# A change to a kernel

A Trainium2 kernel in Tile. Each change is traced through the code before it is run; then its result is given, and at the end why.

## The inputs

From the reference program:

~~~python
kernel_name = 'mk_conv_preact_d2_conv_nhwc192_68cd6d'
~~~

The reference program's inputs, by name, type and shape:

~~~text
x: float32 [8, 96, 96, 192]
L0_conv_W_in: float32 [192, 384]
L0_conv_b_in: float32 [384]
L0_conv_conv_w: float32 [384, 1, 3, 3]
L0_conv_ln_g: float32 [384]
L0_conv_ln_b: float32 [384]
L0_conv_W_out: float32 [384, 192]
L0_conv_b_out: float32 [192]
L1_conv_dw_kernel: float32 [7, 7, 1, 192]
L1_conv_dw_bias: float32 [192]
L1_conv_ln_gamma: float32 [192]
L1_conv_ln_beta: float32 [192]
L1_conv_w0: float32 [192, 768]
L1_conv_b0: float32 [768]
L1_conv_w1: float32 [768, 192]
L1_conv_b1: float32 [192]
L1_conv_gamma: float32 [192]
~~~

## The kernel

This version passes the check below. Parts that the changes do not touch are left out, as marked.

~~~python
from contextlib import ExitStack
import concourse.bass as bass
import concourse.tile as tile
from concourse import mybir
from concourse.masks import make_identity
from concourse._compat import with_exitstack
F32 = mybir.dt.float32
AF = mybir.ActivationFunctionType
ALU = mybir.AluOpType
AX = mybir.AxisListType
PSUM = bass.MemoryType.PSUM
DRAM = bass.MemoryType.DRAM
GROUPS = 32
GN_EPS = 1e-5
DECAY = 0.6
GAIN = 0.4
LN0_EPS = 1e-5
LN1_EPS = 1e-6
def rsqrt_eps(nc, pool, out, var, eps, neg_half, tag):
    rows, n = out.shape
    t = pool.tile([rows, n], F32, tag=tag, name=tag)
    nc.vector.tensor_scalar(t, var, eps, None, ALU.add)
    nc.gpsimd.tensor_tensor(out, t, neg_half[:rows, :n], ALU.pow)
def norm_steps(nc, pool, psum, tag, st, avg, count, neg_half, at_once):
# ... lines 25 to 27 left out
    rb = pool.tile([128, 2], F32, tag="gn_rb", name="gn_rb")
    t = {}
    def bank():
        return psum.tile([128, 512], F32, tag=tag, name="gn_ps")
    def means():
        ms = pool.tile([rows, 128], F32, tag="gn_ms", name="gn_ms")
        nc.vector.memset(ms[:, n:], 0.0)
        nc.vector.tensor_reduce(ms[:, :n], sv[:, :, :, 1], AX.X, ALU.add)
        ps = bank()
        nc.tensor.matmul(ps[:, :n], avg, ms[:, :n], start=True, stop=True)
        nc.tensor.matmul(ps[:, n : n + 1], ms, avg[:, 0:1], start=True, stop=True)
        t["ps"] = ps
    def take_means():
        ps = t["ps"]
        t["gm"] = gm = pool.tile([rows, n], F32, tag="gn_gm", name="gn_gm")
        nc.vector.tensor_scalar(gm, ps[:rows, :n], 1.0 / sub, None, ALU.mult)
        t["mean"] = mean = pool.tile([128, 1], F32, tag="gn_mean", name="gn_mean")
        nc.vector.tensor_scalar(mean, ps[:, n : n + 1], -1.0 / sub, None, ALU.mult)
    def squares():
        gm = t["gm"]
        d = pool.tile([rows, n, sub], F32, tag="gn_d", name="gn_d", bufs=1)
# ... lines 49 to 55 left out
        ds = pool.tile([rows, 128], F32, tag="gn_ds", name="gn_ds")
# ... lines 57 to 61 left out
    def take_squares():
        ps = t["ps"]
        t["ve"] = ve = pool.tile([128, 1], F32, tag="gn_ve", name="gn_ve")
        nc.vector.tensor_scalar(ve, ps[:, 0:1], 1.0 / sub, GN_EPS, ALU.mult, ALU.add)
    def powers():
        nc.gpsimd.tensor_tensor(rb[:, 0:1], t["ve"], neg_half[:, 0:1], ALU.pow)
    def shift():
        nc.vector.tensor_tensor(rb[:, 1:2], t["mean"], rb[:, 0:1], ALU.mult)
    both = lambda *fs: lambda: [f() for f in fs]
# ... lines 71 to 95 left out
):
    nc = tc.nc
    B, S, _, D = x.shape
    C = W_in.shape[1]
    EXP = w0.shape[1]
    assert x.shape[2] == S and D == 2 * S and C % 128 == 0 and EXP % 128 == 0
    NC = C // 128
    NE = EXP // 128
    GB = min(4, B)
    NG = B // GB
    L = 2 * S - 1
    GS = D // GROUPS
    const = ctx.enter_context(tc.tile_pool(name="const", bufs=1))
    dram = ctx.enter_context(tc.tile_pool(name="dram", bufs=1, space=DRAM))
    RB = 32
    NJ = S // RB
    P_d = dram.tile([NG, C, RB + 2, GB, NJ, S], F32, name="P_d")
    CS = 2 * C // 3
    M_d = [dram.tile([S, n, B, S], F32, name=f"M_{n}") for n in (CS, C - CS)]
    PH = 3
    WV = S // PH
    NH = B // 2
    NV = 2
    WQ = WV // NV
    GC = 2 * GS
    NGC = D // GC
    ROWS = S * PH
    X1_d = [
        dram.tile([NH * ROWS + 1, NGC, NV, GC * WQ], F32, name=f"X1_{hf}") for hf in range(2)
    ]
    Y_d = [dram.tile([ROWS, GROUPS, NH, NV, GS * WQ], F32, name=f"Y_{hf}") for hf in range(2)]
    ZL = 2 * RB + 2
    Z0_d = dram.tile([C, 3, ZL], F32, name="Z0_d")
    ZB_d = dram.tile([RB + 4, C, 3, RB], F32, name="ZB_d")
    HB = 21
    ZO = PH * (HB - 4)
    ZS = ZO + PH * 7
    ZW = 2 * ZS + 64
    Z1_d = dram.tile([D, PH, ZW + 64], F32, name="Z1_d")
    Z2_d = dram.tile([64, D, ZW], F32, name="Z2_d")
    ident = const.tile([128, 128], F32, name="ident")
    make_identity(nc, ident)
    neg_half = const.tile([128, 64], F32, name="neg_half")
    nc.vector.memset(neg_half, -0.5)
    CC = 4
# ... lines 141 to 145 left out
    SQ = 1.0 - DECAY * DECAY
    KAPPA = 1.0 / (0.25 * GAIN * SQ)
    ab_pool = ExitStack()
    mp = ab_pool.enter_context(tc.tile_pool(name="ab_const", bufs=1))
    mix = mp.tile([128, NJ, 128], F32, name="mix")
    zero = mp.tile([128, GB, S], F32, name="zero")
    nc.gpsimd.memset(zero, 0.0)
    nc.gpsimd.memset(mix, 0.0)
    dec = mp.tile([S, S], F32, name="dec")
    nc.vector.memset(dec, DECAY)
    nc.vector.memset(dec[:, 0:1], 0.0)
    up = mp.tile([S, S], F32, name="up")
    down = mp.tile([S, S], F32, name="down")
# ... lines 159 to 167 left out
    WA = 8
    DH = D - 128
# ... lines 170 to 175 left out
    with ExitStack() as ph:
        cp = ph.enter_context(tc.tile_pool(name="a_const", bufs=1))
        xp = ph.enter_context(tc.tile_pool(name="a_x", bufs=6))
        sp = ph.enter_context(tc.tile_pool(name="a_small", bufs=2))
        tp = ph.enter_context(tc.tile_pool(name="a_t", bufs=2))
        op = ph.enter_context(tc.tile_pool(name="a_out", bufs=2))
        zp = ph.enter_context(tc.tile_pool(name="zprep", bufs=1))
        ps_t = ph.enter_context(tc.tile_pool(name="a_ps_t", bufs=2, space=PSUM))
        ps_m = ph.enter_context(tc.tile_pool(name="a_ps_m", bufs=2 * NC, space=PSUM))
        avg = cp.tile([S, 128], F32, name="avg")
        nc.vector.memset(avg, 1.0 / S)
        win = cp.tile([128, 3, C], F32, name="win")
        for p, k, c in spans:
            nc.scalar.dma_start(win[p, k], W_in[c])
        bin_ = cp.tile([128, NC], F32, name="bin_")
        with nc.allow_non_contiguous_dma(reason="one bias per partition"):
            nc.scalar.dma_start(bin_, b_in.rearrange("(m p) -> p m", p=128))
        member = cp.tile([128, 2, GROUPS, GS], F32, name="member")
# ... lines 194 to 199 left out
        k0 = zp.tile([128, NC, 3, 3], F32, name="k0")
        k1 = zp.tile([49, D], F32, name="k1")
        z0 = zp.tile([128, NC, 3, ZL], F32, name="z0")
        z1 = zp.tile([S, 2, PH, ZW + 64], F32, name="z1")
        k1t = zp.tile([S, 2, 7, 7], F32, name="k1t")
        pad = zp.tile([S, D * WV // S], F32, name="pad")
        def load_kernels():
            for z in (z0, z1, pad):
                nc.gpsimd.memset(z, 0.0)
            nc.sync.dma_start(
                k0.rearrange("p m a b -> p m (a b)"),
                conv_w.rearrange("(m p) o a b -> p m (o a b)", p=128),
            )
            nc.sync.dma_start(k1, dw_kernel.rearrange("a b o c -> (a b) (o c)"))
        def spread_kernels():
# ... lines 215 to 219 left out
            kps = ps_t.tile([128, 512], F32, tag="pt", name="kps")
# ... lines 221 to 236 left out
        def store_kernels():
            nc.sync.dma_start(
                Z0_d.rearrange("(m p) t l -> p m (t l)", p=128),
                z0.rearrange("p m t l -> p m (t l)"),
            )
            nc.sync.dma_start(Z1_d.rearrange("(i c) p l -> c i p l", c=S), z1)
            for x1 in X1_d:
                nc.sync.dma_start(
                    x1[NH * ROWS].rearrange("g a n -> (g a n)").rearrange("(i n) -> i n", i=S),
                    pad,
                )
        NK = RB // WA
        xq = {}
        def load_a(n, j):
            b, k = divmod(n, NK)
            if j == 0:
                xq[n] = xp.tile([S, NJ, WA, D], F32, tag="xq", name=f"xq_{n}")
            w = j * RB + k * WA
            nc.sync.dma_start(xq[n][:, j], x[b, :, w : w + WA, :])
        def stats_a(b):
            st = sp.tile([S, GROUPS, NK, 6], F32, tag="gn_st", name="gn_st")
            def step(k, g):
                nc.vector.bn_stats(
                    st[:, g, k],
                    xq[b * NK + k].rearrange("p j w c -> p (j w) c")[:, :, g * GS : (g + 1) * GS],
                )
            last, rb = norm_steps(nc, sp, ps_t, "pt", st, avg, NJ * WA * GS // 2, neg_half, True)
            cols = sp.tile([128, 3, 2], F32, tag="cols", name="cols")
            held = []
            def spread():
                ps = ps_t.tile([128, 512], F32, tag="pt", name="ps_col")
                for k, lo in enumerate((0, 128, DH)):
                    nc.tensor.matmul(
                        ps[:, 2 * k : 2 * k + 2],
                        memberf[:, lo : lo + 128],
                        rb,
                        start=True,
                        stop=True,
                    )
                held.append(ps)
            def keep():
                nc.vector.tensor_copy(cols.rearrange("p k a -> p (k a)"), held[0][:, 0:6])
            bn = [lambda k=k, g=g: step(k, g) for k in range(NK) for g in range(GROUPS)]
            return bn, last + [spread, keep], cols
        def turn(u, cols, xT, k):
            xw = xq[u // NJ][:, u % NJ].rearrange("p (j i) c -> p j (i c)", i=2)
            pt = ps_t.tile([128, WA // 2, S], F32, tag="pt", name="pt")
            for j in range(WA // 2):
                nc.tensor.transpose(
                    pt[:, j], xw[:, j, k * 128 : (k + 1) * 128], ident[:S, :S]
                )
            sc, bi = cols[:, k, 0:1], cols[:, k, 1:2]
            if k == 1:
                nc.vector.tensor_scalar(xT[:, k], pt, sc, bi, ALU.mult, ALU.add)
            else:
                nc.scalar.activation(xT[:, k], pt, AF.Identity, bias=bi, scale=sc)
        def project_full(xT):
            pms = {}
            for m in range(NC):
                for q in range(2):
                    pms[m, q] = ps_m.tile([128, WA // 2, S], F32, tag="pm", name="pm")
# ... lines 298 to 344 left out
        def zero_edge(i):
            g, m, e = i // (2 * NC), i // 2 % NC, i % 2
            nc.gpsimd.dma_start(
                P_d[g, m * 128 : (m + 1) * 128, RB + e, :, e * (NJ - 1)], zero
            )
        def fill_mix(i):
            for k, (ck, jk) in enumerate(place[i]):
                for n, (cn, jn) in enumerate(place[i]):
                    if ck == cn < CC - 1:
                        nc.vector.tensor_copy(
                            mix[k * RB : (k + 1) * RB, i, n * RB : (n + 1) * RB],
                            down[jk * RB : (jk + 1) * RB, jn * RB : (jn + 1) * RB],
                        )
        def rows_1(p):
            n = -(-(64 - p) // PH)
            src = bass.AP(
                tensor=Z1_d.tensor,
                offset=Z1_d.offset + p * (ZW + 64),
                ap=[[PH * (ZW + 64), D], [PH, n], [1, ZW]],
            )
            nc.sync.dma_start(Z2_d[p::PH].rearrange("r c l -> c r l"), src)
        def rows_0(kh):
            src = bass.AP(
                tensor=Z0_d.tensor,
                offset=Z0_d.offset + kh * ZL + 1,
                ap=[[3 * ZL, C], [1, RB], [1, RB]],
            )
            nc.sync.dma_start(ZB_d[:RB, :, kh].rearrange("r c o -> c r o"), src)
        def rows_edge(i):
            src = bass.AP(
                tensor=Z0_d.tensor,
                offset=Z0_d.offset + (i % 2) * (RB + 1),
                ap=[[3 * ZL, C], [ZL, 3], [1, RB]],
            )
            nc.sync.dma_start(ZB_d[RB + i], src)
        n_t = S // WA
        n_x = B * NK
        rest = {3: spread_kernels, 4: store_kernels}
# ... lines 383 to 390 left out
        with tc.manual_schedule():
# ... lines 392 to 401 left out
            xT = tp.tile([128, 3, WA // 2, S], F32, tag="xT", name="xT")
            for k in range(3):
                turn(0, cols, xT, k)
            for b in range(B):
                more = b + 1 < B
                for t in range(n_t):
# ... lines 408 to 416 left out
                    def ahead(n):
                        if more:
                            for _ in range(n):
                                bn.pop(0)()
                    def end(i):
                        if more:
                            for _ in range(ends.get((t, i), 0)):
                                last.pop(0)()
                    cur = xT
                    if t + 1 < n_t or more:
                        to = cols if t + 1 < n_t else nxt_cols
                        xT = tp.tile([128, 3, WA // 2, S], F32, tag="xT", name="xT")
# ... lines 429 to 432 left out
                    if j == 0:
                        po = op.tile([128, NC, WA, NJ, S], F32, tag="po", name="po")
# ... lines 435 to 447 left out
    NI = len(place)
    by_tile = dict(reuse_waits="tile")
    with ExitStack() as ph:
        bp_ = ph.enter_context(tc.tile_pool(name="b_in", bufs=4, **by_tile))
        wp = ph.enter_context(tc.tile_pool(name="b_work", bufs=6, **by_tile))
        op = ph.enter_context(tc.tile_pool(name="b_out", bufs=3, **by_tile))
        ps_c = ph.enter_context(tc.tile_pool(name="b_ps_c", bufs=1, space=PSUM, **by_tile))
        ps_l = ph.enter_context(tc.tile_pool(name="b_ps_l", bufs=4, space=PSUM, **by_tile))
        ps_a = ph.enter_context(tc.tile_pool(name="b_ps_a", bufs=2, space=PSUM, **by_tile))
        decay = ps_c.tile([128, B, S], F32, name="decay")
# ... lines 458 to 460 left out
        def load_b(k):
            c = slice(k * CC, (k + 1) * CC)
            band = bp_.tile([128, CC, 3, RB], F32, tag="band", name=f"band0_{k}")
            pin = bp_.tile([128, CC, GB, NJ, S], F32, tag="pin", name=f"pin_{k}")
# ... lines 465 to 476 left out
        def conv_b(band, pin, i, last):
            pls = [ps_l.tile([128, GB, S], F32, tag="pl", name="pl") for _ in range(NG)]
# ... lines 479 to 490 left out
            loc = wp.tile([128, NG, GB * S], F32, tag="loc", name="loc")
# ... lines 492 to 497 left out
        def mix_b(loc, last, mo, i):
            for q in range(NG):
                pa = ps_a.tile([128, GB * S], F32, tag="pa", name="pa")
# ... lines 501 to 511 left out
        def scan_down(loc):
            z = wp.tile([128, NG, GB * S], F32, tag="z", name="z")
            zf = z.rearrange("p q n -> p (q n)")
            nc.vector.tensor_tensor_scan(
                zf, decay_f, loc.rearrange("p q n -> p (q n)"), 0.0, ALU.mult, ALU.add
            )
            ends = zf.rearrange("p (b h) -> p b h", h=S)[:, :, S - 1]
            nc.gpsimd.tensor_scalar(ends, ends, 1.0 / SQ, None, ALU.mult)
            return z
        def scan_up(z):
            zr = z.rearrange("p q n -> p (q n)")[:, ::-1]
            nc.vector.tensor_tensor_scan(zr, decay_f, zr, 0.0, ALU.mult, ALU.add)
        def store_steps(mo, o, i, engs=(nc.gpsimd,)):
            m, lo = divmod(o * 2 * CC, CS)
            runs, steps = [], []
# ... lines 527 to 543 left out
        with tc.manual_schedule():
            loads = [load_b(k) for k in range(3)]
            locs, lasts, zs, mos, todo = {}, {}, {}, {}, []
            def add(k, i):
                m = mos[k // 2][:, k % 2, i].rearrange("p q (j n) -> p q j n", j=3)
                z = zs.pop((k, i)).rearrange("p q (n j) -> p q j n", j=3)
                eng = nc.vector if k == n_k - 1 and i else nc.gpsimd
                eng.tensor_tensor(m, m, z, ALU.add)
            up_next = None
            for n in range(NI * (n_k + 1)):
                k, i = divmod(n, NI)
                z = None
                if k < n_k:
                    if i == 0:
# ... lines 558 to 560 left out
                        lasts[k] = wp.tile(
# ... lines 562 to 571 left out
                if k:
                    k -= 1
                    if i == 0 and k % 2 == 0:
                        mos[k // 2] = op.tile(
# ... lines 576 to 591 left out
    cp = ctx.enter_context(tc.tile_pool(name="e_const", bufs=1, **by_tile))
    w0w = cp.tile([128, 2, EXP], F32, name="w0w")
    w1g = cp.tile([128, NE, D], F32, name="w1g")
    b0g = cp.tile([128, NE], F32, name="b0g")
    b1g = cp.tile([128, D], F32, name="b1g")
    NI = D // GC
    dwb = cp.tile([128, NI, GS], F32, name="dwb")
    aff = cp.tile([128, 2, 2], F32, name="aff")
# ... lines 600 to 645 left out
    NT = 3
    HG = HB - 6
    NB = 2 * NT
    KB = HB * PH
    assert (NB - 1) * HG + HB == S
    early = ctx.enter_context(tc.tile_pool(name="d_early", bufs=1, **by_tile))
    s1 = early.tile([128, 2, NH, 2, GROUPS], F32, name="s1")
    todo = [(hf, i) for hf in range(2) for i in range(NI)]
    N1 = NI + 3
    d_pools = [early, None]
    raws, bands, xins, yos = {}, {}, {}, {}
    def load_raw(n, t):
        hf, i = todo[n]
        own = 0 < n < N1 and (n % 2 == 0 or t == NT - 1)
        raw = d_pools[own].tile(
            [128, NH, NV, GC, WQ], F32, tag="raw", name="raw", bufs=4 if own else 2
        )
        raws[n, t] = raw
        row = NGC * NV * GC * WQ
        run = NV * GC * WQ
        x1 = X1_d[hf]
        for g, eng in enumerate((nc.sync, nc.gpsimd)):
            src = bass.AP(
                tensor=x1.tensor,
# ... lines 670 to 675 left out
    def load_band(n):
        i = todo[n][1]
        pool = d_pools[0 if n >= N1 else n % 2]
        bands[n] = band = pool.tile([128, GC, ZW], F32, tag="band", name="band1")
        g = i % 2
        (nc.sync, nc.gpsimd)[g].dma_start(
            band[g * 64 : (g + 1) * 64].rearrange("q c l -> q (c l)"),
            Z2_d[:, i * GC : (i + 1) * GC].rearrange("r c l -> r (c l)"),
        )
    def scale_steps(n):
        hf, i = todo[n]
        steps = []
        def scale(t, k, b):
            if (t, k, b) == (0, 0, 0):
                pool = d_pools[0 if n >= N1 else n % 2]
                xins[n] = pool.tile([128, NT, NH, GC, WV], F32, tag="xin", name="xin")
            c = slice(k * GS, (k + 1) * GS)
            sc, sh = (s1[:, hf, b, e, 2 * i + k : 2 * i + k + 1] for e in range(2))
            to = xins[n][:, t, b, c].rearrange("q c (a v) -> q a c v", a=NV)
            of = raws[n, t][:, b, :, c]
            if n == 1:
                nc.scalar.activation(to, of, AF.Identity, bias=sh, scale=sc)
            else:
                nc.vector.tensor_scalar(to, of, sc, sh, ALU.mult, ALU.add)
        def spread():
            g, band = i % 2, bands[n]
            nc.vector.tensor_copy(
                band[(1 - g) * 64 : (2 - g) * 64], band[g * 64 : (g + 1) * 64]
            )
        for t in range(NT):
            for b in range(NH):
                for k in range(2):
                    steps.append(lambda t=t, k=k, b=b: scale(t, k, b))
        return steps + [spread]
    n_s = PH * NV
    gn_pool = ExitStack()
    gp = gn_pool.enter_context(tc.tile_pool(name="gn", bufs=1, side="right", **by_tile))
    blk = gp.tile([128, 128], F32, name="blk")
    pick = gp.tile([128, NH, 128], F32, name="pick")
    lsc = gp.tile([128, D], F32, name="lsc")
    sts = {}
    def norm_c(hf, bank):
        sub = 2 * n_s
        count = NT * GS * WQ // 2
        sv = sts[hf].rearrange("p n k (e t) -> p n (k e) t", t=3)
        rb = gp.tile([128, 2, GROUPS], F32, tag="gn_rb", name="gn_rb")
        t = {}
        def means():
            ms = gp.tile([128, GROUPS], F32, tag="gn_ms", name="gn_ms")
            nc.vector.tensor_reduce(ms, sv[:, :, :, 1], AX.X, ALU.add)
            t["ps"] = bank()
            nc.tensor.matmul(t["ps"][:, :GROUPS], blk, ms, start=True, stop=True)
        def squares():
            t["gm"] = gm = gp.tile([128, GROUPS], F32, tag="gn_gm", name="gn_gm")
            nc.vector.tensor_scalar(gm, t["ps"][:, :GROUPS], 1.0 / sub, None, ALU.mult)
            d = gp.tile([128, GROUPS, sub], F32, tag="gn_d", name="gn_d")
            nc.vector.tensor_tensor(
                d,
                sv[:, :, :, 1],
                gm.unsqueeze(2).to_broadcast([128, GROUPS, sub]),
                ALU.subtract,
            )
# ... lines 738 to 741 left out
            ds = gp.tile([128, GROUPS], F32, tag="gn_ds", name="gn_ds")
# ... lines 743 to 745 left out
        def powers():
            ve = gp.tile([128, GROUPS], F32, tag="gn_ve", name="gn_ve")
            nc.vector.tensor_scalar(
                ve, t["ps"][:, :GROUPS], 1.0 / sub, GN_EPS, ALU.mult, ALU.add
            )
            nc.gpsimd.tensor_tensor(rb[:, 0], ve, neg_half[:, :GROUPS], ALU.pow)
        def shift():
            nc.vector.scalar_tensor_tensor(
                rb[:, 1], t["gm"], -1.0, rb[:, 0], ALU.mult, ALU.mult
            )
        def spread():
            t["ps"] = ps = bank()
            w = 2 * GROUPS
            for b in range(NH):
                nc.tensor.matmul(
                    ps[:, b * w : (b + 1) * w],
                    pick[:, b],
                    rb.rearrange("p a g -> p (a g)"),
                    start=True,
                    stop=True,
                )
        def keep():
            nc.vector.tensor_copy(
                s1[:, hf].rearrange("p b a g -> p (b a g)"),
                t["ps"][:, : NH * 2 * GROUPS],
            )
        return [means, squares, powers, shift, spread, keep]
    with ExitStack() as ph:
        cp = ph.enter_context(tc.tile_pool(name="c_const", bufs=1, **by_tile))
        xp = ph.enter_context(tc.tile_pool(name="c_x", bufs=2, **by_tile))
        ip = ph.enter_context(tc.tile_pool(name="c_in", bufs=4, **by_tile))
        sp = ph.enter_context(tc.tile_pool(name="c_small", bufs=2, **by_tile))
        ps_s = ph.enter_context(tc.tile_pool(name="c_ps_s", bufs=1, space=PSUM, **by_tile))
        ps_t = ph.enter_context(tc.tile_pool(name="c_ps_t", bufs=3, space=PSUM, **by_tile))
        ps_o = ph.enter_context(tc.tile_pool(name="c_ps_o", bufs=4, space=PSUM, **by_tile))
        NJ3 = 3
        QH = S // NJ3
        wc = cp.tile([128, NC, D + 1], F32, name="wc")
        nc.vector.memset(wc, 1.0 / C)
        cst = cp.tile([128, D], F32, name="cst")
# ... lines 786 to 792 left out
        with tc.tile_pool(name="c_prep", bufs=1, **by_tile) as pp:
            wo = pp.tile([128, NC, D], F32, name="wo")
            nc.sync.dma_start(wo, W_out.rearrange("(m p) d -> p m d", p=128))
            gb = pp.tile([128, 2, NC], F32, name="gb")
# ... lines 797 to 799 left out
            bo = pp.tile([128, D], F32, name="bo")
            nc.sync.dma_start(bo, b_out.partition_broadcast(128))
            mean_w = pp.tile([128, 128], F32, name="mean_w")
            nc.vector.memset(mean_w, 1.0 / C)
            lnb = pp.tile([128, NC, 128], F32, name="lnb")
            ps = ps_s.tile([128, 512], F32, tag="gn_ps", name="ps_w")
# ... lines 806 to 821 left out
        def place_c(u):
            hf, n = divmod(u, ROWS // NJ3)
            return (hf, *divmod(n, WV))
        def load_c(u):
            hf, p, v = place_c(u)
            w = v * PH + p
            mt = ip.tile([128, NC, NH * S], F32, tag="mt", name="mt")
# ... lines 829 to 835 left out
            xr = ip.tile([128, NJ3, D], F32, tag="xr", name="xr", bufs=5)
# ... lines 837 to 841 left out
        def block_c(mt, po, var, j):
            pt = ps_t.tile([128, C], F32, tag="pt", name="pt")
# ... lines 844 to 848 left out
            mean = sp.tile([128, 1], F32, tag="mean", name="mean", bufs=4)
            nc.scalar.copy(mean, po[:, D:])
            sq = sp.tile([128, C], F32, tag="sq", name="sq", bufs=1)
# ... lines 852 to 854 left out
        def scale_c(var):
            ve = sp.tile([128, NJ3], F32, tag="ve", name="ve")
            nc.vector.tensor_scalar(ve, var, 1.0 / C, LN0_EPS * KAPPA**2, ALU.mult, ALU.add)
            rs = sp.tile([128, NJ3], F32, tag="rs", name="rs")
            nc.gpsimd.tensor_tensor(rs, ve, neg_half[:, :NJ3], ALU.pow)
            return rs
        def finish_c(x1c, v, pos, rs, xr):
            for j in range(NJ3):
                nc.vector.scalar_tensor_tensor(
                    x1c[:, j, :, v],
                    pos[j][:, :D],
                    rs[:, j : j + 1],
                    xr[:, j],
                    ALU.mult,
                    ALU.add,
                )
        def group_steps(x1c, n):
            hf, n = divmod(n, n_s)
            if n == 0:
                sts[hf] = gp.tile([128, GROUPS, n_s, 6], F32, tag="gn_st", name="gn_st")
            st = sts[hf]
            def step(g):
                nc.vector.bn_stats(
                    st[:, g, n],
                    x1c[:, :, g * GS : (g + 1) * GS].rearrange("p j c v -> p j (c v)"),
                )
            bn = [lambda g=g: step(g) for g in range(GROUPS)]
            steps = [bn[j : j + 3] for j in range(0, len(bn), 3)]
            if (hf, n) == (0, n_s - 1):
                bank = lambda: ps_s.tile([128, 512], F32, tag="gn_ps", name="gn_ps")
                steps += [[f] for f in norm_c(0, bank)]
            return steps
        NX = 4
        def store_c(x1c, n, j, q):
            hf, n = divmod(n, n_s)
            p, a = divmod(n, NV)
            r = j * PH + p
            k = slice(q * NGC // NX, (q + 1) * NGC // NX)
            nc.sync.dma_start(
                X1_d[hf][r : r + 127 * NJ3 * PH + 1 : NJ3 * PH, k, a],
                x1c[:, j].rearrange("i (g c) v -> i g (c v)", c=GC)[:, k],
            )
        n_u = 2 * PH * WV
# ... lines 898 to 900 left out
        with tc.manual_schedule():
            weights = load_weights()
            for u in range(n_u + 1):
# ... lines 904 to 925 left out
                if u < n_u:
# ... lines 927 to 930 left out
                    var = sp.tile([128, NJ3], F32, tag="var", name="var")
                    pa = ps_o.tile([128, 2, D + 1], F32, tag="po", name="po")
                    pb = ps_o.tile([128, 2, D + 1], F32, tag="po", name="po")
# ... lines 934 to 939 left out
                if held is not None:
                    n, v = divmod(u - 1, WQ)
                    if v == 0:
                        x1c = xp.tile([128, NJ3, D, WQ], F32, tag="x1c", name="x1c")
# ... lines 944 to 958 left out
    WE = 8
    NJ3 = 3
    per = WQ // WE
    n_y = 2 * PH * NV * NJ3
    n_u = n_y * per
    NP = WE // 2
    CK = 32
    HV = WE // 2
    ya, yb, rs_, yTs, gs, hps = {}, {}, {}, {}, {}, {}
    out_f = out.rearrange("b h w c -> (b h) w c")
    ip = ctx.enter_context(tc.tile_pool(name="e_in", bufs=2, **by_tile))
    sp = ctx.enter_context(tc.tile_pool(name="e_small", bufs=3, **by_tile))
    ps_h = ctx.enter_context(tc.tile_pool(name="e_ps_h", bufs=6, space=PSUM, **by_tile))
    ps_y = ctx.enter_context(tc.tile_pool(name="d_ps", bufs=2, space=PSUM, **by_tile))
    ring = [0]
    def bank(pool=None):
        if pool is None:
            pool = ps_h if ring[0] % 8 < 6 else ps_y
            ring[0] += 1
        return pool.tile([128, 512], F32, tag="hp", name="hp")
    def conv_d(n, c, pool=None):
        hf, i = todo[n]
        xin, band = xins[n], bands[n]
        if c == 0:
            po = d_pools[0 if n >= N1 else n % 2]
            yos[n] = po.tile([128, NB, NH * NV, GS, WQ], F32, tag="yo", name="yo")
# ... lines 985 to 1009 left out
    def store_d(n):
        hf, i = todo[n]
        yf = yos.pop(n).rearrange("q l n c v -> q l (n c v)")
        e = 3 * PH
        m = HG * PH
        for k, eng in enumerate((nc.sync, nc.gpsimd)):
            y_d = Y_d[hf][:, 2 * i + k].rearrange("r b a n -> r (b a n)")
            eng.dma_start(
# ... lines 1018 to 1022 left out
    def place(n):
        n, j = divmod(n, NJ3)
        n, a = divmod(n, NV)
        return (*divmod(n, PH), a, j)
    def load_y(n):
        hf, p, a, j = place(n)
        ya[n] = ip.tile([128, NH, CK, WQ], F32, tag="ya", name=f"ya_{n}")
        yb[n] = ip.tile([128, NH * CK * WQ + HV], F32, tag="yb", name=f"yb_{n}")
        y = Y_d[hf][(NJ3 - 1 - j) * PH + PH - 1 - p :: NJ3 * PH]
        main = CK // GS
        for q in range(8):
            if q < 4:
                chunk, dst = q, ya[n][q * CK : (q + 1) * CK].rearrange("i b c v -> i b (c v)")
            else:
                chunk, at = 4 + q % 2, HV if q < 6 else 0
                dst = yb[n][(q - 4) * CK : (q - 3) * CK, at : at + NH * CK * WQ].rearrange(
                    "i (b n) -> i b n", b=NH
                )
            for b in range(NH):
                nc.sync.dma_start(
                    dst[:, b, : main * GS * WQ].rearrange("i (g n) -> i g n", g=main),
                    y[:, chunk * main : (chunk + 1) * main, b, a],
                )
            c = chunk * (CK - main * GS)
            g, c = GROUPS - 2 + c // GS, c % GS
            nc.sync.dma_start(
                dst[:, :, main * GS * WQ :],
                y[:, g, :, a, c * WQ : (c + CK - main * GS) * WQ],
            )
    def load_r(n):
        hf, p, a, j = place(n)
        rs_[n] = rp.tile([128, D, WQ], F32, tag="r", name=f"r_{n}")
        r = j * PH + p
        nc.sync.dma_start(
            rs_[n].rearrange("i (g c) v -> i g (c v)", c=GC),
            X1_d[hf][r : r + 127 * NJ3 * PH + 1 : NJ3 * PH, :, a],
        )
    def bias_r(n):
        nc.gpsimd.tensor_tensor(
            rs_[n], rs_[n], b1g.unsqueeze(2).to_broadcast([128, D, WQ]), ALU.add
        )
    def view_b(n):
        return yb[n][:, HV:].rearrange("p (b c v) -> p b c v", b=NH, c=CK)
    def norm_steps_e(u):
        n, t = divmod(u, per)
        t_ = {}
        def both():
            return (
                (ya[n][:, :, :, t * WE : (t + 1) * WE], slice(0, WE)),
                (view_b(n)[:, :, :, t * WE : t * WE + HV], slice(WE, WE + HV)),
            )
        def gather(name):
            s, T = t_["s"], sp.tile([CK, 6, NH, WE], F32, tag="T", name="T", bufs=2)
            for q in range(4):
                nc.vector.tensor_copy(T[:, q], s[q * CK : (q + 1) * CK, :, :WE])
            for q in range(4):
                nc.vector.tensor_copy(
                    T[:, 4 + q % 2, :, q // 2 * HV : (q // 2 + 1) * HV],
                    s[q * CK : (q + 1) * CK, :, WE:],
                )
            t_[name] = tot = sp.tile([CK, NH, WE], F32, tag=name, name=name, bufs=2)
            nc.vector.tensor_reduce(tot, T.rearrange("i k b v -> i b v k"), AX.X, ALU.add)
        def spread(name):
            tot = t_[name]
            t_["m"] = m = sp.tile([128, NH, WE + HV], F32, tag="m", name="m", bufs=2)
            for q in range(4):
                p = slice(q * CK, (q + 1) * CK)
                nc.vector.tensor_copy(m[p, :, :WE], tot)
                nc.vector.tensor_copy(
                    m[p, :, WE:], tot[:, :, q // 2 * HV : (q // 2 + 1) * HV]
                )
        def apply(op):
            m = t_["m"]
            for y, w in both():
                nc.vector.tensor_tensor(
                    y, y, m[:, :, w].unsqueeze(2).to_broadcast(list(y.shape)), op
                )
        def sums():
            t_["s"] = s = sp.tile([128, NH, WE + HV], F32, tag="s", name="s", bufs=2)
            for y, w in both():
                nc.vector.tensor_reduce(
                    s[:, :, w], y.rearrange("p b c v -> p b v c"), AX.X, ALU.add
                )
        def mean():
            gather("tot")
            nc.vector.tensor_scalar(t_["tot"], t_["tot"], 1.0 / D, None, ALU.mult)
            spread("tot")
        def center():
            apply(ALU.subtract)
            t_["sq"] = sq = sp.tile([128, NH, WE + HV, CK], F32, tag="sq", name="sq", bufs=1)
            for y, w in both():
                nc.scalar.activation(
                    sq[:, :, w].rearrange("p b v c -> p b c v"), y, AF.Square
                )
        def squares():
            t_["s"] = s = sp.tile([128, NH, WE + HV], F32, tag="s", name="s", bufs=2)
            nc.vector.tensor_reduce(s, t_["sq"], AX.X, ALU.add)
        def powers():
            gather("var")
            var = t_["var"]
            nc.vector.tensor_scalar(var, var, 1.0 / D, LN1_EPS, ALU.mult, ALU.add)
            t_["rs"] = rs = sp.tile([CK, NH, WE], F32, tag="rs", name="rs", bufs=2)
            nc.gpsimd.tensor_tensor(
                rs.rearrange("i b v -> i (b v)"),
                var.rearrange("i b v -> i (b v)"),
                neg_half[:CK, : NH * WE],
                ALU.pow,
            )
        def scale():
            spread("rs")
            apply(ALU.mult)
        return [sums, mean, center, squares, powers, scale]
    def turn_in(u, k):
        if u >= n_u:
            return
        n, t = divmod(u, per)
        if k == 0:
            yTs[u] = yp.tile([128, 3, HV, NH, CK], F32, tag="yT", name="yT")
        at = t * WE + (HV if k == 2 else 0)
        y = view_b(n) if k == 1 else ya[n]
        nc.vector.transpose(
            yTs[u][:, k, :, :, ::-1],
            y[:, :, :, at : at + HV].rearrange("p b c v -> p v b c"),
        )
    def first_layer(u, part, parts, pool):
        if u == n_u:
            return
        if part == 0:
            gs[u] = tp.tile([128, NE, 2, NP * 128], F32, tag="g", name="g")
        yT, g = yTs[u].rearrange("p k v b i -> p k (v b i)"), gs[u]
        ms = range(part * NE // parts, (part + 1) * NE // parts)
        for m in ms:
            for q in range(2):
                hps[m, q] = bank(pool)
                nc.tensor.matmul(
                    hps[m, q],
                    w0w[:, 0, m * 128 : (m + 1) * 128],
                    yT[:, 2 * q],
                    start=True,
                    stop=False,
                )
        for m in ms:
            for q in range(2):
                p = slice(q * DH, (q + 1) * DH)
                nc.tensor.matmul(
                    hps[m, q],
                    w0w[p, 1, m * 128 : (m + 1) * 128],
                    yT[p, 1],
                    start=False,
                    stop=True,
                )
        for m in ms:
            for q in range(2):
                nc.scalar.activation(
                    g[:, m, q], hps[m, q], AF.Gelu, bias=b0g[:, m : m + 1], scale=1.0
                )
    def second_layer(u, k, pool):
        if u < 0:
            return
        g = gs[u]
        po = bank(pool)[:, : 2 * D].rearrange("p (q d) -> p q d", q=2)
        for q in range(2):
            for m in range(NE):
                nc.tensor.matmul(
                    po[:, q],
                    g[:, m, q, k * 128 : (k + 1) * 128],
                    w1g[:, m],
                    start=(m == 0),
                    stop=(m == NE - 1),
                )
        n, t = divmod(u, per)
        hf, p, a, j = place(n)
        v = t * WE + k
        xo = tp.tile([128, 2, D], F32, tag="xo", name="xo", bufs=3)
        nc.vector.tensor_tensor(
            xo,
            po,
            rs_[n][:, :, v : v + HV + 1 : HV].rearrange("i c v -> i v c"),
            ALU.add,
        )
        w = (a * WQ + v) * PH + p
        r = hf * NH * S + j
        nc.gpsimd.dma_start(
            out_f[r : r + 127 * NJ3 + 1 : NJ3, w : w + HV * PH + 1 : HV * PH], xo
        )
    assert NP == 4
    with tc.manual_schedule():
        with tc.tile_pool(name="d_own", bufs=1, side="right", **by_tile) as own:
# ... lines 1211 to 1214 left out
            for n in range(N1):
# ... lines 1216 to 1225 left out
                if n == N1 - 1:
                    for step in norm_steps_e(0):
                        step()
                else:
                    if n + 2 < N1:
                        for t in range(NT):
                            load_raw(n + 2, t)
                    for step in scale_steps(n + 1):
                        step()
                for c in range(GS):
                    conv_d(n, c)
            load_y(1)
            store_d(N1 - 1)
            load_band(N1)
            for t in range(NT - 1):
                load_raw(N1, t)
        gn_pool.close()
        yp = ctx.enter_context(tc.tile_pool(name="e_yT", bufs=2, side="right", **by_tile))
        rp = ctx.enter_context(tc.tile_pool(name="e_r", bufs=2, side="right", **by_tile))
        tp = ctx.enter_context(tc.tile_pool(name="e_t", bufs=2, side="right", **by_tile))
        slots = []
        for n in range(N1, len(todo)):
            more = n + 1 < len(todo)
            scales = scale_steps(n)
            per_t = len(scales) // NT
            slots += [scales[:per_t], scales[per_t : 2 * per_t], scales[2 * per_t :]]
            slots[-3].append(lambda n=n: load_raw(n, NT - 1))
            if more:
                for t in range(NT - 1):
                    slots[t - 2].append(lambda n=n, t=t: load_raw(n + 1, t))
            slots += [[lambda n=n, c=c: conv_d(n, c, ps_y)] for c in range(GS)]
            slots[-1].append(lambda n=n: store_d(n))
            if more:
                slots[-1].append(lambda n=n: load_band(n + 1))
        def slot():
            if slots and u >= 2:
                for step in slots.pop(0):
                    step()
        load_r(0)
        for k in range(3):
            turn_in(0, k)
        for step in norm_steps_e(1):
            step()
        bias_r(0)
        for u in range(n_u + 1):
            n, t = divmod(u, per)
            early_half = u < n_u // 2
            parts, pool = (3, ps_h) if early_half else (2, None)
            if not early_half:
                assert not slots
            norms = norm_steps_e(u + 2) if u + 2 < n_u else [lambda: None] * 6
            norms = iter(norms)
            first_layer(u, 0, parts, pool)
            turn_in(u + 1, 0)
            turn_in(u + 1, 2)
            turn_in(u + 1, 1)
            if t == 0 and n + 2 < n_y and u < n_u:
                assert n + 2 < n_y // 2 or not slots
                load_y(n + 2)
            slot()
            if t == 1 and n + 1 < n_y:
                load_r(n + 1)
            next(norms)()
            second_layer(u - 1, 0, pool)
            slot()
            next(norms)()
            if early_half:
                first_layer(u, 1, parts, pool)
            second_layer(u - 1, 1, pool)
            slot()
            next(norms)()
            if t == 1 and n + 1 < n_y:
                bias_r(n + 1)
            if not early_half:
                first_layer(u, 1, parts, pool)
            next(norms)()
            second_layer(u - 1, 2, pool)
            slot()
            next(norms)()
            if early_half:
                first_layer(u, 2, parts, pool)
            second_layer(u - 1, 3, pool)
            slot()
            next(norms)()
_INS = [
# ... lines 1311 to 1328 left out
def kernel(**inputs):
# ... lines 1330 to 1336 left out
    for name in _INS:
        a = _np.ascontiguousarray(inputs[name])
        arrays[f"in_{name}_dram"] = a
        args.append(
            nc.dram_tensor(
                f"in_{name}_dram", a.shape, _mybir.dt.from_np(a.dtype), kind="ExternalInput"
            ).ap()
        )
    shape = inputs["x"].shape
    args.append(nc.dram_tensor("out_0_dram", shape, F32, kind="ExternalOutput").ap())
    with _tile.TileContext(nc) as tc:
# ... lines 1348 to 1351 left out
~~~

## The check

Each version is built for the chip and then run in the instruction-level simulator with its race detector on. The run must end, and the outputs must be finite and agree with the reference within bounds. A version can fail by a data race, a semaphore race, a deadlock, NaN or inf, wrong values, a read of memory that it has not written, or a refusal by the build. The simulator fills memory that was never written with NaN and refuses most reads of bytes that still belong to an earlier tile. Tile gives a tile its slot at its first write; tiles of one tag take their slots in the order in which the code first writes them, while other ready work may be reordered; a deadlock over slots is found when the kernel is built. The race detector takes semaphore waits and drains, with what follows from them, as order. Queue order serves between TensorE's matmuls and transposes, except in the row-tile case below; on another engine it does not order a compute instruction's write after an earlier compute instruction's read, whatever the distance. It also counts as data races, when nothing orders them, two engines on one PSUM bank and 32-partition quadrant, reads included; two matmuls from different row tiles of one tiling mode into one bank and quadrant; and two Pool instructions in which different Q7 cores both read or both write the same 16 partitions, the cores being counted from each operand's start partition. A wait on an engine's compute instruction covers its earlier compute instructions. Most reads of SBUF or PSUM bytes last written under another tensor's name are refused, padding included.

## Change 1, to the kernel above

~~~diff
--- before.py
+++ after.py
@@ -693,7 +693,7 @@
             sc, sh = (s1[:, hf, b, e, 2 * i + k : 2 * i + k + 1] for e in range(2))
             to = xins[n][:, t, b, c].rearrange("q c (a v) -> q a c v", a=NV)
             of = raws[n, t][:, b, :, c]
-            if n == 1:
+            if n == 1 or n >= N1:
                 nc.scalar.activation(to, of, AF.Identity, bias=sh, scale=sc)
             else:
                 nc.vector.tensor_scalar(to, of, sc, sh, ALU.mult, ALU.add)
@@ -1028,6 +1028,7 @@
         hf, p, a, j = place(n)
         ya[n] = ip.tile([128, NH, CK, WQ], F32, tag="ya", name=f"ya_{n}")
         yb[n] = ip.tile([128, NH * CK * WQ + HV], F32, tag="yb", name=f"yb_{n}")
+        nc.gpsimd.memset(yb[n][2 * CK :, NH * CK * WQ :], 0.0)
         y = Y_d[hf][(NJ3 - 1 - j) * PH + PH - 1 - p :: NJ3 * PH]
         main = CK // GS
         for q in range(8):
@@ -1066,51 +1067,55 @@
     def norm_steps_e(u):
         n, t = divmod(u, per)
         t_ = {}
-        def both():
+        def both(w):
             return (
-                (ya[n][:, :, :, t * WE : (t + 1) * WE], slice(0, WE)),
-                (view_b(n)[:, :, :, t * WE : t * WE + HV], slice(WE, WE + HV)),
-            )
-        def gather(name):
-            s, T = t_["s"], sp.tile([CK, 6, NH, WE], F32, tag="T", name="T", bufs=2)
+                ya[n][:, :, :, t * WE : (t + 1) * WE],
+                view_b(n)[:, :, :, t * WE : t * WE + w],
+            )
+        def total():
+            T = sp.tile([CK, 4, NH, WE + HV], F32, tag="T", name="T", bufs=2)
             for q in range(4):
-                nc.vector.tensor_copy(T[:, q], s[q * CK : (q + 1) * CK, :, :WE])
+                nc.vector.tensor_copy(T[:, q], t_["s"][q * CK : (q + 1) * CK])
+            t_["tot"] = tot = sp.tile([CK, NH, WE], F32, tag="tot", name="tot", bufs=2)
+            nc.vector.tensor_reduce(
+                tot, T[:, :, :, :WE].rearrange("i q b v -> i b v q"), AX.X, ALU.add
+            )
+            rest = T[:, :, :, WE:]
+            nc.vector.tensor_tensor(rest[:, 0::2], rest[:, 0::2], rest[:, 1::2], ALU.add)
+            tv = tot.rearrange("i b (h w) -> i h b w", h=2)
+            nc.vector.tensor_tensor(tv, tv, rest[:, 0::2], ALU.add)
+            return tot
+        def spread(of):
+            t_["m"] = m = sp.tile([128, 2, NH, WE], F32, tag="m", name="m", bufs=2)
             for q in range(4):
-                nc.vector.tensor_copy(
-                    T[:, 4 + q % 2, :, q // 2 * HV : (q // 2 + 1) * HV],
-                    s[q * CK : (q + 1) * CK, :, WE:],
-                )
-            t_[name] = tot = sp.tile([CK, NH, WE], F32, tag=name, name=name, bufs=2)
-            nc.vector.tensor_reduce(tot, T.rearrange("i k b v -> i b v k"), AX.X, ALU.add)
-        def spread(name):
-            tot = t_[name]
-            t_["m"] = m = sp.tile([128, NH, WE + HV], F32, tag="m", name="m", bufs=2)
-            for q in range(4):
-                p = slice(q * CK, (q + 1) * CK)
-                nc.vector.tensor_copy(m[p, :, :WE], tot)
-                nc.vector.tensor_copy(
-                    m[p, :, WE:], tot[:, :, q // 2 * HV : (q // 2 + 1) * HV]
-                )
+                mq = m[q * CK : (q + 1) * CK]
+                if q < 2:
+                    nc.vector.tensor_copy(mq, of.unsqueeze(1).to_broadcast([CK, 2, NH, WE]))
+                else:
+                    nc.vector.tensor_copy(mq[:, 0], of)
+                    nc.vector.tensor_copy(
+                        mq[:, 1].rearrange("i b (h w) -> i b h w", h=2),
+                        of.rearrange("i b (h w) -> i b h w", h=2)[:, :, ::-1],
+                    )
         def apply(op):
-            m = t_["m"]
-            for y, w in both():
+            for k, y in enumerate(both(WE)):
                 nc.vector.tensor_tensor(
-                    y, y, m[:, :, w].unsqueeze(2).to_broadcast(list(y.shape)), op
+                    y, y, t_["m"][:, k].unsqueeze(2).to_broadcast(list(y.shape)), op
                 )
         def sums():
             t_["s"] = s = sp.tile([128, NH, WE + HV], F32, tag="s", name="s", bufs=2)
-            for y, w in both():
+            for y, w in zip(both(HV), (slice(0, WE), slice(WE, WE + HV))):
                 nc.vector.tensor_reduce(
                     s[:, :, w], y.rearrange("p b c v -> p b v c"), AX.X, ALU.add
                 )
         def mean():
-            gather("tot")
-            nc.vector.tensor_scalar(t_["tot"], t_["tot"], 1.0 / D, None, ALU.mult)
-            spread("tot")
+            tot = total()
+            nc.vector.tensor_scalar(tot, tot, 1.0 / D, None, ALU.mult)
+            spread(tot)
         def center():
             apply(ALU.subtract)
             t_["sq"] = sq = sp.tile([128, NH, WE + HV, CK], F32, tag="sq", name="sq", bufs=1)
-            for y, w in both():
+            for y, w in zip(both(HV), (slice(0, WE), slice(WE, WE + HV))):
                 nc.scalar.activation(
                     sq[:, :, w].rearrange("p b v c -> p b c v"), y, AF.Square
                 )
@@ -1118,8 +1123,7 @@
             t_["s"] = s = sp.tile([128, NH, WE + HV], F32, tag="s", name="s", bufs=2)
             nc.vector.tensor_reduce(s, t_["sq"], AX.X, ALU.add)
         def powers():
-            gather("var")
-            var = t_["var"]
+            var = total()
             nc.vector.tensor_scalar(var, var, 1.0 / D, LN1_EPS, ALU.mult, ALU.add)
             t_["rs"] = rs = sp.tile([CK, NH, WE], F32, tag="rs", name="rs", bufs=2)
             nc.gpsimd.tensor_tensor(
@@ -1129,7 +1133,7 @@
                 ALU.pow,
             )
         def scale():
-            spread("rs")
+            spread(t_["rs"])
             apply(ALU.mult)
         return [sums, mean, center, squares, powers, scale]
     def turn_in(u, k):
@@ -1264,8 +1268,9 @@
         load_r(0)
         for k in range(3):
             turn_in(0, k)
-        for step in norm_steps_e(1):
-            step()
+        last = norm_steps_e(1)
+        while len(last) > 1:
+            last.pop(0)()
         bias_r(0)
         for u in range(n_u + 1):
             n, t = divmod(u, per)
@@ -1273,40 +1278,39 @@
             parts, pool = (3, ps_h) if early_half else (2, None)
             if not early_half:
                 assert not slots
-            norms = norm_steps_e(u + 2) if u + 2 < n_u else [lambda: None] * 6
-            norms = iter(norms)
+            scale_next, last = last[-1], norm_steps_e(u + 2) if u + 2 < n_u else [lambda: None] * 6
             first_layer(u, 0, parts, pool)
+            scale_next()
+            last.pop(0)()
+            slot()
+            if t == 1 and n + 1 < n_y:
+                load_r(n + 1)
+            second_layer(u - 1, 0, pool)
             turn_in(u + 1, 0)
+            last.pop(0)()
+            slot()
+            if early_half:
+                first_layer(u, 1, parts, pool)
             turn_in(u + 1, 2)
+            second_layer(u - 1, 1, pool)
+            last.pop(0)()
+            slot()
             turn_in(u + 1, 1)
             if t == 0 and n + 2 < n_y and u < n_u:
                 assert n + 2 < n_y // 2 or not slots
                 load_y(n + 2)
-            slot()
-            if t == 1 and n + 1 < n_y:
-                load_r(n + 1)
-            next(norms)()
-            second_layer(u - 1, 0, pool)
-            slot()
-            next(norms)()
-            if early_half:
-                first_layer(u, 1, parts, pool)
-            second_layer(u - 1, 1, pool)
-            slot()
-            next(norms)()
             if t == 1 and n + 1 < n_y:
                 bias_r(n + 1)
             if not early_half:
                 first_layer(u, 1, parts, pool)
-            next(norms)()
             second_layer(u - 1, 2, pool)
+            last.pop(0)()
             slot()
-            next(norms)()
             if early_half:
                 first_layer(u, 2, parts, pool)
+            last.pop(0)()
             second_layer(u - 1, 3, pool)
             slot()
-            next(norms)()
 _INS = [
     "x",
     "L0_conv_W_in",
~~~

### Trace

**Step 1. Hunks.**
- H1, `scale`: steps with `n >= N1` move from VectorE `tensor_scalar` to ScalarE `activation`; touches `raws`, `xins`, `s1`.
- H2, `load_y`: new GpSimd memset of `yb[n][2*CK:, NH*CK*WQ:]`.
- H3, `norm_steps_e`: `both(w)`; `total()` with `T` [32,4,NH,12] and one tag "tot"; `m` becomes [128,2,NH,8]; `apply` covers WE columns of `view_b`.
- H4, `scale`/`powers` call the new helpers.
- H5, prologue: `norm_steps_e(1)` runs five steps and holds back `scale`.
- H6, main loop: `scale(u+1)` moves into trip u; `turn_in`, `load_y` and the norm steps are re-placed.

**Step 2. Constants.** D=192, so S=96, GS=6, WV=32, WQ=16, WE=8, HV=4, CK=32, per=2, n_y=36, n_u=72. The stores cover 128 rows at step 3, which is 384 = NH·S, so NH=4. A `yb` row is 2048+4 = 2052 elements.

**Step 3. H1.** ScalarE Identity with [128,1] bias and scale in SBUF is the form already used for `n == 1`, on the same access patterns. The value `of*sc + sh` is unchanged and Tile supplies the waits.

**Step 4. Layout of `yb`.** For q=4,5 (`at = HV`), partitions 0–63 receive columns [4, 2052). For q=6,7 (`at = 0`), partitions 64–127 receive [0, 2048). `view_b` is `yb[:, 4:]`, so view element (b,c,v) is column 4 + (b·32+c)·16 + v. The lower half sees data v. The upper half sees data v+4, running into the next c row when v+4 ≥ 16.

**Step 5. Does the wider `apply` read unwritten bytes?** At t=1 it covers view v 8..15. For b=3, c=31 that is columns 2044..2051. On partitions 64–127 columns 2048..2051 get no DMA. H2 writes exactly `[64:, 2048:]` under the name `yb_{n}`, and `load_y` is the only place `yb` is made, so `load_y(0)` and `load_y(1)` get it as well. Columns 0..3 of partitions 0–63 stay unwritten, but the view starts at column 4. The read is covered.

**Step 6. Is the memset legal and ordered?** It targets SBUF, 64 partitions from partition 64, 4 fp32 each. It is the slot's first write and waits on the release of `yb[n-2]`. Counting cores from the operand's start, cores 0–3 write partitions 64–127 here, and so do the other `yb` memsets on the same slot. No other Pool instruction writes `yb`: `bias_r` writes `rs_`, the `pow` writes `rs`; but `bias_r` starts at partition 0, so cores 4–7 write partitions 64–127 there, and that pair needs an order although the tiles differ. The DMAs write disjoint columns on those partitions.

**Step 7. Does the wider `apply` damage data needed later?**
- t=0: lower half changes data v 0..7; upper half changes data 4..11.
- t=1 needs lower data 8..11 and upper data 12..15 (view 8..11 on both). Neither was touched at t=0: upper data 8..11 is changed but belongs to the lower half's duty, and lower data 4..7 belongs to the upper half's.
- t=1 changes view 8..15. On the upper half, view 12..15 is data 0..3 of row c+1 (or the pad). In view terms that is columns distinct from view 0..11 of any row, since view v 12..15 of row c is its own address. Nothing reads view 12..15 except `apply`.
- `turn_in(u,1)` and `both(HV)` read only view t·8..t·8+3.

The extra columns hold raw finite data or zero, minus a finite mean, times a finite scale: finite junk that no consumer reads.

**Step 8. Values in `total`.** `T[:, q]` is quadrant q of `s`. The reduce over q of `[:WE]` gives chunks 0–3 per pixel. `rest[:, 0::2] += rest[:, 1::2]` gives q0+q1 (chunks 4,5, pixels 0..3) and q2+q3 (chunks 4,5, pixels 4..7). `tv` as "i h b w" adds index h=0 to pixels 0..3 and h=1 to pixels 4..7. This equals the old six-way sum. Both SBUF inputs start at partition 0, so the Trainium skill's rule in "VectorE: DVE Perf Modes" on two inputs starting in different quadrants is not touched. Output and second input occupy disjoint q slices; each pattern has three free dims.

**Step 9. Values in `spread`.** For q<2 both k slices get `of`; the first four columns of k=1 are pixels 0..3, as needed. For q≥2, k=1 gets halves swapped by `[:, :, ::-1]`, so columns 0..3 hold pixels 4..7, matching the upper half. All 128×2×4×8 elements are written before `apply`. The source patterns are a step-0 broadcast and a step of −4 on a middle dim; `to_broadcast` and `::-1` both serve VectorE operands in this kernel, and the counts agree with the outputs. In `apply`, `m[:, k]` broadcast is [128,4,32,8], the shape of both `y`.

**Step 10. Order in the loop.** Before the loop five pops leave `[scale(1)]`. Trip 0: `scale_next = last[-1]` is scale(1); the tuple takes `last[-1]` before rebinding. Five `last.pop(0)()` calls run sums to powers of unit 2, leaving scale(2). `scale_next()` precedes all three `turn_in(u+1, k)`. Trip 69 starts unit 71; trip 70 runs scale(71) and gets six no-ops; trips 71 and 72 pop five of six, with `turn_in` returning early. Every unit is scaled once, before its transpose.

**Step 11. Slots.**
- "tot" (2 slots): mean's tile is read by `spread`, var's by the `pow`; each is done before the tile two later.
- "rs" (2): rs(u+1) is read at the start of trip u; rs(u+2) is written at its end.
- "m" (2): scale(u+1) then mean(u+2), each consumed at once by `apply`.
- "ya"/"yb" (2): at trip u=2n, `load_y(n+2)` takes the slot of tile n. Its last uses are scale(2n+1) and `turn_in(2n+1, 0/2/1)`, all traced earlier in that trip; `load_y` follows `turn_in(u+1, 1)`. Sums of unit 2n+4 start at trip 2n+2, after the load.
- "yT" (2): yT(u+1) takes the slot of yT(u−1), last read in trip u−1.

Could the memset block the Pool queue? At trip 2n it waits for `turn_in(2n+1,1)` on VectorE. That depends on rs(2n+1) from the earlier trip and on TensorE work already traced. Every wait points back in program order, so no cycle forms.

**Step 12. `Y_d` readiness.** `assert n + 2 < n_y // 2 or not slots`: len(todo)=32, N1=19, so 13×9 = 117 slots at five per trip from u=2 are empty after trip 25. The first test is at u=32, and `slot()` still runs five times per trip. The bodies of `conv_d` and `store_d` are left out.

**Step 13. Space.** Per partition: `T` 768 B before and after; `m` 192 to 256 B in two slots (+128 B); tag "var" goes (−256 B). The total does not grow. PSUM requests keep their order.

**Step 14. Forecast.** No certain fault was found. The riskiest new access is `apply` at t=1 reading `yb` columns 2048..2051 on partitions 64–127, closed by `nc.gpsimd.memset(yb[n][2 * CK :, NH * CK * WQ :], 0.0)`. The remaining risks, in order, are a builder refusal of the swapped or broadcast copy and a race report around the Pool memset. The version should pass.

Verdict before the run: it passes the check (chance of passing: 80 in 100).

### Result

The version passed the check.

## Why change 1 passed

A near version read memory that it had not written, or went out of bounds:

~~~text
RuntimeError: Attempt to read data for sbuf tensor yb_0_33723 (id: 3428) accessed memory that's potentially conflicting with
  - x1c_29766 (line 943, id: 2988)
~~~

From that version to this one:

~~~diff
--- before.py
+++ after.py
@@ -1029,4 +1029,5 @@
         ya[n] = ip.tile([128, NH, CK, WQ], F32, tag="ya", name=f"ya_{n}")
         yb[n] = ip.tile([128, NH * CK * WQ + HV], F32, tag="yb", name=f"yb_{n}")
+        nc.gpsimd.memset(yb[n][2 * CK :, NH * CK * WQ :], 0.0)
         y = Y_d[hf][(NJ3 - 1 - j) * PH + PH - 1 - p :: NJ3 * PH]
         main = CK // GS
~~~

The rule stands under "The check", and the message is a case of it: most reads of bytes last written under another tensor's name are refused, padding included, so it does not matter that nothing consumes the result.

A `yb` row is `NH * CK * WQ + HV` = 2048 + 4 = 2052 columns. For q = 6, 7, `at` is 0, so the DMAs fill only columns 0..2047 of partitions 64–127. `view_b` starts at column 4. The old `both()` read `t * WE : t * WE + HV`, ending at column 4 + 127·16 + 11 = 2047; that bound protected the passing kernel. The new `apply` uses `both(WE)` and at t = 1 ends at column 2051.

`nc.gpsimd.memset(yb[n][2 * CK :, NH * CK * WQ :], 0.0)` writes exactly those four columns on those 64 partitions under `yb`'s name. Without it they still belong to the earlier tenant, which the message names: `yb_0_33723` against `x1c_29766`. The message names no instruction; the reader is likely `apply(ALU.subtract)` in `center` of `norm_steps_e(1)`, the first t = 1 unit on `yb_0`.

Values hold because `sums`, the Square and `turn_in` read only HV view columns, and `[:, :, ::-1]` hands the upper partitions pixels 4..7. On a chip the pad would likely feed only unconsumed columns (not run).

The trace in hindsight. Step 11's "each consumed at once" is loose for `mean`: its `m` is read by `apply` only in `center`, one norm step later, though no other `m` is written in between. Step 5 decided it: columns 2044..2051 at b=3, c=31, of which 2048..2051 are covered on partitions 64–127 by the memset; the near version's message confirms that read. Step 2 inferred NH=4 from the 384-row stores; step 5 assumed the unprinted `load_y(0)` call; step 12 rested on the left-out bodies of `conv_d` and `store_d`; step 9 closed the legality of the swapped and broadcast copies by likeness to other operands. The result settles both doubts of step 14 for the build and the simulator: the copies were accepted and the Pool memset raised no race report. It settles nothing about the chip.

To carry over. When an in-place operation is widened over an offset view of a tile that DMAs fill at different column offsets per partition range, compute the last column read on each range and find who writes it under that tile's name, even if no consumer uses those columns.
